# A change to a kernel

A Trainium2 kernel in Tile for eight cores. Each change is traced through the code before it is run; then its result is given, and at the end why.

## The inputs

From the reference program:

~~~python
kernel_name = 'mk_adj_resnorm_d2_adj_r2_677684'
~~~

The reference program's inputs, by name, type and shape, before any split over the cores:

~~~text
x: bfloat16 [4096, 128]
adj: bfloat16 [4096, 4096]
L0_gnn_W1: bfloat16 [128, 128]
L0_gnn_b1: bfloat16 [128]
L0_gnn_W2: bfloat16 [128, 128]
L0_gnn_b2: bfloat16 [128]
L1_gnn_ff0_w: bfloat16 [2, 128, 128]
L1_gnn_ff1_w: bfloat16 [2, 128, 128]
L1_gnn_attn_w: bfloat16 [2, 256]
L1_gnn_g1: bfloat16 [128]
L1_gnn_b1: bfloat16 [128]
L1_gnn_g2: bfloat16 [128]
L1_gnn_b2: bfloat16 [128]
~~~

## The kernel

This version passes the check below. Lines that stand in the diff are not repeated here, as marked.

~~~python
from concourse import mybir
# ... lines 2 to 7 stand in the diff
EPS = 1e-5
BOUND = 30.0
G8 = [list(range(8))]
def input_shard_spec():
    rows = (("core_a", "core_b", "hbm"), None)
# ... lines 13 to 294 stand in the diff
~~~

## The check

Each version is built for the chip and then run in the instruction-level simulator with its race detector on. The run must end, and the outputs must be finite and agree with the reference within bounds. A version can fail by a data race, a semaphore race, a deadlock, NaN or inf, wrong values, a read of memory that it has not written, or a refusal by the build. The simulator fills memory that was never written with NaN and refuses most reads of bytes that still belong to an earlier tile. Tile gives a tile its slot at its first write; tiles of one tag take their slots in the order in which the code first writes them, while other ready work may be reordered; a deadlock over slots is found when the kernel is built.

## Change 1, to the kernel above

~~~diff
--- before.py
+++ after.py
@@ -2,6 +2,7 @@
 import concourse.bass as bass
 from concourse.masks import make_identity
 BF = mybir.dt.bfloat16
+F16 = mybir.dt.float16
 F32 = mybir.dt.float32
 ALU = mybir.AluOpType
 ACTF = mybir.ActivationFunctionType
@@ -13,282 +14,457 @@
     return {"adj": rows, "x": rows}
 def kernel(tc, ins, outs):
     nc = tc.nc
-    out = outs[0]
+    with tc.sbuf_pool(name="sb", bufs=1) as sb, tc.psum_pool(name="ps", bufs=1) as ps:
+        with tc.manual_schedule():
+            body(tc, nc, ins, outs[0], sb, ps)
+def body(tc, nc, ins, out, sb, ps):
     V, S, T, P = nc.vector, nc.scalar, nc.tensor, nc.gpsimd
-    with tc.sbuf_pool(name="sb", bufs=1) as sb, tc.psum_pool(name="ps", bufs=1) as ps:
-        ident = sb.tile([128, 128], BF, name="ident")
-        make_identity(nc, ident[:])
-        identf = sb.tile([128, 128], F32, name="identf")
-        V.tensor_copy(identf[:], ident[:])
-        onesf = sb.tile([128, 128], F32, name="onesf")
-        V.memset(onesf[:], 1.0)
-        one1 = sb.tile([1, 128], BF, name="one1")
-        V.memset(one1[:], 1.0)
-        ceps = sb.tile([128, 1], F32, name="ceps")
-        V.memset(ceps[:], EPS)
-        ceps2 = sb.tile([128, 1], F32, name="ceps2")
-        V.memset(ceps2[:], EPS * EPS)
-        adjv = ins["adj"][:, :].rearrange("(p t) j -> t p j", t=4)
-        A = [sb.tile([128, 4096], BF, tag="big", bufs=4, name=f"A{t}") for t in range(4)]
-        for t in range(4):
-            for q in range(2):
-                nc.sync.dma_start(out=A[t][:, q * 2048:(q + 1) * 2048], in_=adjv[t][:, q * 2048:(q + 1) * 2048])
-        xs = sb.tile([128, 4, 128], BF, name="xs")
-        S.dma_start(out=xs[:], in_=ins["x"][:, :].rearrange("(p t) f -> p t f", t=4))
-        def load(name, src, shape):
-            tl = sb.tile(shape, BF, name=name)
-            S.dma_start(out=tl[:], in_=src)
-            return tl
-        W1 = load("W1", ins["L0_gnn_W1"][:, :], [128, 128])
-        W2 = load("W2", ins["L0_gnn_W2"][:, :], [128, 128])
-        ff0 = load("ff0", ins["L1_gnn_ff0_w"][:, :, :].rearrange("k c f -> c k f"), [128, 2, 128])
-        ff1 = load("ff1", ins["L1_gnn_ff1_w"][:, :, :].rearrange("k c f -> c k f"), [128, 2, 128])
-        cols = sb.tile([128, 9], BF, name="cols")
-        with nc.allow_non_contiguous_dma("small parameter columns"):
-            S.dma_start(out=cols[:, 0:4], in_=ins["L1_gnn_attn_w"][:, :].rearrange("k (s c) -> c (k s)", s=2))
-            for k, nm in enumerate(["L1_gnn_g1", "L1_gnn_b1", "L1_gnn_g2", "L1_gnn_b2", "L0_gnn_b1"]):
-                S.dma_start(out=cols[:, 4 + k:5 + k], in_=ins[nm][:].unsqueeze(1))
-        b2row = load("b2row", ins["L0_gnn_b2"][:].unsqueeze(0), [1, 128])
-        colf = sb.tile([128, 9], F32, name="colf")
-        V.tensor_copy(colf[:], cols[:])
-        g1c, b1c, g2c, b2c, bgc = (colf[:, 4 + k:5 + k] for k in range(5))
-        onesb = sb.tile([128, 128], BF, name="onesb")
-        V.memset(onesb[:], 1.0)
-        b1bc = sb.tile([128, 128], BF, name="b1bc")
-        V.tensor_scalar(b1bc[:], onesb[:], b1c, None, op0=ALU.mult)
-        b2bc = sb.tile([128, 128], BF, name="b2bc")
-        V.tensor_scalar(b2bc[:], onesb[:], b2c, None, op0=ALU.mult)
-        ff1g, ff1T, Wx, VsB = [], [], [], []
-        vd = sb.tile([128, 2], BF, name="vd")
-        kst = sb.tile([128, 4], F32, name="kst")
-        v0 = ps.tile([128, 4], F32, tag="sm", bufs=2, name="v0")
-        for h in range(2):
-            for s_ in range(2):
-                T.matmul(v0[:, 2 * h + s_:2 * h + s_ + 1], lhsT=ff0[:, h, :], rhs=cols[:, 2 * h + s_:2 * h + s_ + 1], start=True, stop=True, skip_group_check=True)
-        v0b = sb.tile([128, 4], BF, name="v0b")
-        V.tensor_copy(v0b[:], v0[:])
-        vg = sb.tile([128, 4], F32, name="vg")
-        V.tensor_scalar(vg[:], v0[:], g1c, None, op0=ALU.mult)
-        V.tensor_copy(vd[:], vg[:].rearrange("p (h s) -> p h s", s=2)[:, :, 1])
-        kps = ps.tile([128, 4], F32, tag="sm", bufs=2, name="kps")
-        T.matmul(kps[:], lhsT=b1bc[:], rhs=v0b[:], start=True, stop=True)
-        V.tensor_copy(kst[:], kps[:])
-        for h in range(2):
-            vb = sb.tile([128, 128], BF, name=f"VsB{h}")
-            V.tensor_scalar(vb[:], onesb[:], vg[:, 2 * h:2 * h + 1], None, op0=ALU.mult)
-            VsB.append(vb)
-            tp = ps.tile([128, 128], BF, tag="sm", bufs=2, name=f"ff0p{h}")
-            T.transpose(tp[:], ff0[:, h, :], ident[:])
-            f0T = sb.tile([128, 128], BF, name=f"f0T{h}")
-            V.tensor_copy(f0T[:], tp[:])
-            f0g = sb.tile([128, 128], F32, name=f"f0g{h}")
-            V.tensor_scalar(f0g[:], tp[:], g1c, None, op0=ALU.mult)
-            sel = sb.tile([128, 128], F32, name=f"sel{h}")
-            V.tensor_scalar(sel[:], onesf[:], identf[:, 127:128], None, op0=ALU.mult)
-            r127 = ps.tile([128, 128], F32, tag="sm", bufs=2, name=f"r127{h}")
-            T.matmul(r127[:], lhsT=sel[:], rhs=f0g[:], start=True, stop=True)
-            wf = sb.tile([128, 128], F32, name=f"wf{h}")
-            V.tensor_tensor(wf[:], f0g[:], r127[:], op=ALU.subtract)
-            bps = ps.tile([128, 128], F32, tag="sm", bufs=2, name=f"bps{h}")
-            T.matmul(bps[:], lhsT=b1bc[:], rhs=f0T[:], start=True, stop=True)
-            wx = sb.tile([128, 129], BF, name=f"wx{h}")
-            V.scalar_tensor_tensor(wx[:, 0:128], bps[:], identf[:, 127:128], wf[:], op0=ALU.mult, op1=ALU.add)
-            V.tensor_copy(wx[:, 128:129], identf[:, 127:128])
-            Wx.append(wx)
-            tp1 = ps.tile([128, 128], BF, tag="sm", bufs=2, name=f"ff1p{h}")
-            T.transpose(tp1[:], ff1[:, h, :], ident[:])
-            f1T = sb.tile([128, 128], BF, name=f"f1T{h}")
-            V.tensor_copy(f1T[:], tp1[:])
-            ff1T.append(f1T)
-            f1g = sb.tile([128, 128], BF, name=f"f1g{h}")
-            V.tensor_scalar(f1g[:], tp1[:], g2c, None, op0=ALU.mult)
-            ff1g.append(f1g)
-        b2p = ps.tile([128, 128], F32, tag="sm", bufs=2, name="b2p")
-        T.matmul(b2p[:], lhsT=one1[:], rhs=b2row[:], start=True, stop=True)
-        xb = sb.tile([128, 4, 128], F32, name="xb")
-        for t in range(4):
-            V.tensor_tensor(xb[:, t, :], xs[:, t, :], b2p[:], op=ALU.add)
-        AT = sb.tile([128, 32, 512], BF, name="AT")
-        rs = sb.tile([128, 4, 2], F32, name="rs")
-        junk = sb.tile([128, 2048], BF, name="junk")
-        dcol = sb.tile([128, 4], F32, name="dcol")
-        DRB = sb.tile([128, 512], F32, name="DRB")
-        xo = sb.tile([128, 4, 128], BF, name="xo")
-        X1 = [sb.tile([128, 8, 128], BF, name=f"X1_{t}") for t in range(4)]
-        X2 = [sb.tile([128, 8, 128], BF, name=f"X2_{t}") for t in range(4)]
-        X3 = [sb.tile([128, 8, 66], F32, name=f"X3_{t}") for t in range(4)]
-        Y = sb.tile([128, 8, 512], BF, name="Y")
-        ev = 0
+    SYNC = mybir.DependencyInfo(mybir.DependencyClass.Sync, mybir.DependencyReason.DATA)
+    def after(inst, dep):
+        tc.add_manual_dep(inst.ins, dep.ins.name, SYNC)
+    def psm(shape, name, dt=F32):
+        return ps.tile(shape, dt, tag="sm", bufs=2, name=name)
+    def ptp(shape, name, dt=F32):
+        return ps.tile(shape, dt, tag="tp", bufs=4, name=name)
+    xs = sb.tile([128, 4, 128], BF, name="xs")
+    S.dma_start(out=xs[:], in_=ins["x"][:, :].rearrange("(p t) f -> p t f", t=4))
+    adjv = ins["adj"][:, :].rearrange("(p t) j -> t p j", t=4)
+    A = [sb.tile([128, 4096], BF, tag="big", bufs=4, name=f"A{t}") for t in range(4)]
+    loads = {}
+    for t in range(4):
+        for q in range(2):
+            loads[t, q] = nc.sync.dma_start(out=A[t][:, q * 2048:(q + 1) * 2048], in_=adjv[t][:, q * 2048:(q + 1) * 2048])
+    def load(name, src, shape):
+        tl = sb.tile(shape, BF, name=name)
+        nc.sync.dma_start(out=tl[:], in_=src)
+        return tl
+    W1 = load("W1", ins["L0_gnn_W1"][:, :], [128, 128])
+    W2 = load("W2", ins["L0_gnn_W2"][:, :], [128, 128])
+    prow = sb.tile([9, 128], BF, name="prow")
+    nc.sync.dma_start(out=prow[0:1, :], in_=ins["L0_gnn_b1"][:].unsqueeze(0))
+    nc.sync.dma_start(out=prow[1:5, :], in_=ins["L1_gnn_attn_w"][:, :].rearrange("k (s c) -> (k s) c", s=2))
+    for k, nm in enumerate(["L1_gnn_g1", "L1_gnn_b1", "L1_gnn_g2", "L1_gnn_b2"]):
+        nc.sync.dma_start(out=prow[5 + k:6 + k, :], in_=ins[nm][:].unsqueeze(0))
+    ff0 = load("ff0", ins["L1_gnn_ff0_w"][:, :, :].rearrange("k c f -> c k f"), [128, 2, 128])
+    ff1 = load("ff1", ins["L1_gnn_ff1_w"][:, :, :].rearrange("k c f -> c k f"), [128, 2, 128])
+    b2b = load("b2b", ins["L0_gnn_b2"][:].unsqueeze(0).broadcast_to([128, 128]), [128, 128])
+    ident = sb.tile([128, 128], BF, name="ident")
+    make_identity(nc, ident[:])
+    S.preload_act_table_set("natural_log_exp_and_others")
+    identf = sb.tile([128, 128], F32, name="identf")
+    V.tensor_copy(identf[:], ident[:])
+    onesf = sb.tile([128, 128], F32, name="onesf")
+    V.memset(onesf[:], 1.0)
+    onesb = sb.tile([128, 128], BF, name="onesb")
+    V.memset(onesb[:], 1.0)
+    ceps = sb.tile([128, 4], F32, name="ceps")
+    V.memset(ceps[:, 0:1], EPS)
+    V.memset(ceps[:, 1:2], EPS * EPS)
+    V.memset(ceps[:, 2:3], 4 * EPS)
+    pid = V.partition_id()
+    nident = sb.tile([128, 128], F16, name="nident")
+    V.tensor_scalar(nident[:], ident[:], -1.0, 1.0, op0=ALU.mult, op1=ALU.add)
+    base = sb.tile([128, 128], F32, name="base")
+    V.tensor_scalar(base[:], identf[:], identf[:, 127:128], None, op0=ALU.subtract)
+    AT = sb.tile([128, 32, 512], BF, name="AT")
+    rs = sb.tile([128, 4, 2], F32, name="rs")
+    junk = sb.tile([128, 2048], BF, name="junk")
+    dcol = sb.tile([128, 4], F32, name="dcol")
+    xo = sb.tile([128, 4, 128], BF, name="xo")
+    X1 = [sb.tile([128, 8, 128], BF, name=f"X1_{t}") for t in range(4)]
+    X2 = [sb.tile([128, 8, 128], BF, name=f"X2_{t}") for t in range(4)]
+    X3 = [sb.tile([128, 8, 66], F32, name=f"X3_{t}") for t in range(4)]
+    Y = sb.tile([128, 8, 512], BF, name="Y")
+    def gather(cc, k, dst, src):
+        inc = cc.remote_dma_broadcast_einops(dst, src, remote_sem=cc.sems[k], repeat="R p f -> S p R f")
+        cc.wait_inc(cc.sems[k], inc, acquire=[dst])
+        return cc.last_trigger
+    zT = ps.tile([128, 512], F32, tag="agg", bufs=2, name="zT")
+    DRB = ps.tile([128, 512], F32, tag="agg", bufs=2, name="DRB")
+    DRS = sb.tile([128, 512], F32, name="DRS")
+    def gcn1(t):
+        if t == 0:
+            for k in range(2):
+                T.matmul(zT[:, k * 128:(k + 1) * 128], lhsT=xo[:, k, :], rhs=ident[:], start=(k == 0), stop=False, skip_group_check=True)
+        if t == 1:
+            for k in range(2, 4):
+                T.matmul(zT[:, k * 128:(k + 1) * 128], lhsT=xo[:, k, :], rhs=ident[:], start=False, stop=False, skip_group_check=True)
+        for r in range(8):
+            T.matmul(zT[:], lhsT=X1[t][:, r, :], rhs=AT[:, t * 8 + r, :], start=False, stop=False, skip_group_check=True)
+    def drb(t):
+        T.matmul(DRB[:, t * 128:(t + 1) * 128], lhsT=onesf[:], rhs=dgs[t][:], start=True, stop=True, skip_group_check=True)
+        S.copy(DRS[:, t * 128:(t + 1) * 128], DRB[:, t * 128:(t + 1) * 128])
+    dgs = []
+    with tc.collective(replica_groups=G8, shared_outs=[x_[:] for x_ in X1], sems=4) as cc:
         for t in range(4):
             Av = A[t][:].rearrange("p (r q s) -> p s r q", r=8, s=4)
-            for q in range(2):
-                V.tensor_scalar(junk[:], A[t][:, q * 2048:(q + 1) * 2048], 1.0, 0.0, op0=ALU.mult, op1=ALU.add, accum_out=rs[:, t, q:q + 1])
-                for sp in range(2):
-                    tp = ps.tile([128, 2, 4, 128], BF, tag="tp", bufs=4, name="tp")
-                    for s_ in range(2):
-                        for r in range(4):
-                            T.transpose(tp[:, s_, r, :], Av[:, sp * 2 + s_, q * 4 + r, :], ident[:])
-                    dst = AT[:].rearrange("p (s r) i -> p s r i", r=8)[:, sp * 2:sp * 2 + 2, q * 4:q * 4 + 4, t * 128:(t + 1) * 128]
-                    if ev % 2 == 0:
-                        V.tensor_copy(dst, tp[:])
-                    else:
-                        S.copy(dst, tp[:])
-                    ev += 1
+            tps = {}
+            def trans(q, sp):
+                tp = ptp([128, 2, 4, 128], "tp", BF)
+                for s_ in range(2):
+                    for r in range(4):
+                        T.transpose(tp[:, s_, r, :], Av[:, sp * 2 + s_, q * 4 + r, :], ident[:])
+                dst = AT[:].rearrange("p (s r) i -> p s r i", r=8)[:, sp * 2:sp * 2 + 2, q * 4:q * 4 + 4, t * 128:(t + 1) * 128]
+                tps[q, sp] = (dst, tp[:])
             deg = sb.tile([128, 1], F32, name=f"deg{t}")
+            dm = sb.tile([128, 1], F32, name=f"dm{t}")
+            gm = sb.tile([128, 1], F32, name=f"gm{t}")
+            trans(0, 0)
+            trans(0, 1)
+            V.tensor_scalar(junk[:], A[t][:, 0:2048], 1.0, 0.0, op0=ALU.mult, op1=ALU.add, accum_out=rs[:, t, 0:1])
+            S.copy(*tps[0, 1])
+            if t == 3:
+                gcn1(1)
+            trans(1, 0)
+            S.copy(*tps[1, 0])
+            trans(1, 1)
+            V.tensor_scalar(junk[:], A[t][:, 2048:4096], 1.0, 0.0, op0=ALU.mult, op1=ALU.add, accum_out=rs[:, t, 1:2])
             V.scalar_tensor_tensor(deg[:], rs[:, t, 0:1], 1.0, rs[:, t, 1:2], op0=ALU.add, op1=ALU.add)
-            dm = sb.tile([128, 1], F32, name=f"dm{t}")
             V.tensor_scalar(dm[:], deg[:], 1e-18, None, op0=ALU.max)
-            gm = sb.tile([128, 1], F32, name=f"gm{t}")
-            V.tensor_scalar(gm[:], deg[:], 0.0, None, op0=ALU.is_gt)
             S.activation(dm[:], dm[:], ACTF.Ln)
             S.activation(dm[:], dm[:], ACTF.Exp, scale=-0.5)
+            S.copy(*tps[1, 1])
+            V.tensor_scalar(gm[:], deg[:], 0.0, None, op0=ALU.is_gt)
+            V.tensor_copy(*tps[0, 0])
             V.tensor_tensor(dcol[:, t:t + 1], dm[:], gm[:], op=ALU.mult)
             V.tensor_scalar(xo[:, t, :], xs[:, t, :], dcol[:, t:t + 1], None, op0=ALU.mult)
-        def gather(cc, k, dst, src):
-            inc = cc.remote_dma_broadcast_einops(dst, src, remote_sem=cc.sems[k], repeat="R p f -> S p R f")
-            cc.wait_inc(cc.sems[k], inc, acquire=[dst])
-        with tc.collective(replica_groups=G8, shared_outs=[x_[:] for x_ in X1], sems=4) as cc:
-            for t in range(4):
-                gather(cc, t, X1[t][:], xo[:, t, :])
-        for t in range(4):
+            trig = gather(cc, t, X1[t][:], xo[:, t, :])
             dg = sb.tile([128, 128], F32, name=f"dg{t}")
-            V.tensor_scalar(dg[:], identf[:], dcol[:, t:t + 1], None, op0=ALU.mult)
-            dp = ps.tile([128, 128], F32, tag="sm", bufs=2, name="dp")
-            T.matmul(dp[:], lhsT=onesf[:], rhs=dg[:], start=True, stop=True)
-            S.copy(DRB[:, t * 128:(t + 1) * 128], dp[:])
-        zT = ps.tile([128, 512], F32, tag="agg", bufs=2, name="zT")
-        for t in range(4):
-            T.matmul(zT[:, t * 128:(t + 1) * 128], lhsT=xo[:, t, :], rhs=ident[:], start=(t == 0), stop=False, skip_group_check=True)
-        for t in range(4):
-            for r in range(8):
-                T.matmul(zT[:], lhsT=X1[t][:, r, :], rhs=AT[:, t * 8 + r, :], start=False, stop=(t == 3 and r == 7), skip_group_check=True)
-        zs = sb.tile([128, 512], BF, name="zs")
-        V.tensor_tensor(zs[:], zT[:], DRB[:], op=ALU.mult)
-        hp = ps.tile([128, 512], F32, tag="sm", bufs=2, name="hp")
-        T.matmul(hp[:], lhsT=W1[:], rhs=zs[:], start=True, stop=True)
-        h1 = sb.tile([128, 512], BF, name="h1")
-        S.activation(h1[:], hp[:], ACTF.Relu, bias=bgc)
-        y2 = sb.tile([128, 4, 128], BF, name="y2")
-        for t in range(4):
-            yp = ps.tile([128, 128], F32, tag="sm", bufs=2, name="yp")
-            T.matmul(yp[:], lhsT=h1[:, t * 128:(t + 1) * 128], rhs=W2[:], start=True, stop=True)
-            V.tensor_scalar(y2[:, t, :], yp[:], dcol[:, t:t + 1], None, op0=ALU.mult)
-        with tc.collective(replica_groups=G8, shared_outs=[x_[:] for x_ in X2], sems=4) as cc:
-            for t in range(4):
-                gather(cc, t, X2[t][:], y2[:, t, :])
-        MK = [sb.tile([128, 8, 512], BF, tag="big", bufs=4, name=f"MK{t}") for t in range(4)]
-        pid = V.partition_id()
-        for t in range(4):
-            for k in range(2):
-                V.tensor_scalar(MK[t][:, k * 4:(k + 1) * 4, :], AT[:, t * 8 + k * 4:t * 8 + (k + 1) * 4, :], 0.0, None, op0=ALU.is_gt)
-            sl = MK[t][:, bass.ds(pid, 1), t * 128:(t + 1) * 128]
+            P.tensor_scalar(dg[:], identf[:], dcol[:, t:t + 1], None, op0=ALU.mult)
+            dgs.append(dg)
+            if t == 0:
+                after(loads[2, 1], trig)
+            if t == 1:
+                after(loads[3, 1], trig)
+            if t == 2:
+                for k in range(2):
+                    drb(k)
+                gcn1(0)
+    MK = {}
+    def masks(t):
+        add = t % 2 == 0
+        MK[t] = sb.tile([128, 8, 512], F16 if add else BF, tag="big", bufs=4, name=f"MK{t}")
+        for k in range(2):
+            src = AT[:, t * 8 + k * 4:t * 8 + (k + 1) * 4, :]
+            if add:
+                V.tensor_scalar(MK[t][:, k * 4:(k + 1) * 4, :], src, 0.0, -60000.0, op0=ALU.is_le, op1=ALU.mult)
+            else:
+                V.tensor_scalar(MK[t][:, k * 4:(k + 1) * 4, :], src, 0.0, None, op0=ALU.is_gt)
+        sl = MK[t][:, bass.ds(pid, 1), t * 128:(t + 1) * 128]
+        if add:
+            V.tensor_tensor(sl, sl, nident[:].unsqueeze(1), op=ALU.mult)
+        else:
             V.tensor_tensor(sl, sl, ident[:].unsqueeze(1), op=ALU.max)
-        o2 = [ps.tile([128, 128], F32, tag="tp", bufs=4, name=f"o2_{t}") for t in range(4)]
+    ctp = psm([128, 16], "ctp", BF)
+    T.transpose(ctp[:, 0:9], prow[:], ident[0:9, 0:9])
+    colf = sb.tile([128, 9], F32, name="colf")
+    S.copy(colf[:], ctp[:, 0:9])
+    cols = sb.tile([128, 4], BF, name="cols")
+    S.copy(cols[:], ctp[:, 1:5])
+    bgc = colf[:, 0:1]
+    g1c, b1c, g2c, b2c = (colf[:, 5 + k:6 + k] for k in range(4))
+    gcn1(2)
+    drb(2)
+    drb(3)
+    masks(0)
+    masks(1)
+    L = sb.tile([128, 128], BF, name="L")
+    P.tensor_scalar(L[:], base[:], g1c, None, op0=ALU.mult)
+    P.tensor_copy(L[:, 127:128], b1c)
+    b2bc = sb.tile([128, 128], BF, name="b2bc")
+    P.tensor_scalar(b2bc[:], onesb[:], b2c, None, op0=ALU.mult)
+    b1bc = sb.tile([128, 128], BF, name="b1bc")
+    P.tensor_scalar(b1bc[:], onesb[:], b1c, None, op0=ALU.mult)
+    y2 = sb.tile([128, 4, 128], BF, name="y2")
+    zs = [sb.tile([128, 128], BF, name=f"zs{i}") for i in range(4)]
+    h1 = [sb.tile([128, 128], BF, name=f"h1{i}") for i in range(4)]
+    yps = {}
+    def bl(i):
+        return slice(i * 128, (i + 1) * 128)
+    def g1m(i):
+        for r in range(8):
+            T.matmul(zT[:, bl(i)], lhsT=X1[3][:, r, :], rhs=AT[:, 24 + r, bl(i)], start=False, stop=(r == 7), skip_group_check=True)
+        V.tensor_tensor(zs[i][:], zT[:, bl(i)], DRS[:, bl(i)], op=ALU.mult)
+    def g1w1(i):
+        hp = psm([128, 128], "hp")
+        T.matmul(hp[:], lhsT=W1[:], rhs=zs[i][:], start=True, stop=True)
+        S.activation(h1[i][:], hp[:], ACTF.Relu, bias=bgc)
+    def g1w2(i):
+        yp = psm([128, 128], "yp")
+        T.matmul(yp[:], lhsT=h1[i][:], rhs=W2[:], start=True, stop=True)
+        V.tensor_scalar(y2[:, i, :], yp[:], dcol[:, i:i + 1], None, op0=ALU.mult)
+        gather(cc, i, X2[i][:], y2[:, i, :])
+    with tc.collective(replica_groups=G8, shared_outs=[x_[:] for x_ in X2], sems=4) as cc:
+        g1m(0)
+        g1m(1)
+        g1w1(0)
+        g1m(2)
+        g1w2(0)
+        g1w1(1)
+        g1m(3)
+        g1w2(1)
+        g1w1(2)
+        g1w2(2)
+        g1w1(3)
+        g1w2(3)
+    xb = sb.tile([128, 4, 128], F32, name="xb")
+    P.tensor_tensor(xb[:], xs[:], b2b[:].unsqueeze(1).broadcast_to([128, 4, 128]), op=ALU.add)
+    v0 = psm([128, 4], "v0")
+    for h in range(2):
+        for s_ in range(2):
+            T.matmul(v0[:, 2 * h + s_:2 * h + s_ + 1], lhsT=ff0[:, h, :], rhs=cols[:, 2 * h + s_:2 * h + s_ + 1], start=True, stop=True, skip_group_check=True)
+    v0b = sb.tile([128, 4], BF, name="v0b")
+    V.tensor_copy(v0b[:], v0[:])
+    vg = sb.tile([128, 4], F32, name="vg")
+    V.tensor_scalar(vg[:], v0[:], g1c, None, op0=ALU.mult)
+    vd = sb.tile([128, 2], BF, name="vd")
+    V.tensor_copy(vd[:], vg[:].rearrange("p (h s) -> p h s", s=2)[:, :, 1])
+    kps = psm([128, 4], "kps")
+    T.matmul(kps[:], lhsT=b1bc[:], rhs=v0b[:], start=True, stop=True)
+    kst = sb.tile([128, 4], F32, name="kst")
+    VsB = []
+    for h in range(2):
+        vb = sb.tile([128, 128], BF, name=f"VsB{h}")
+        V.tensor_scalar(vb[:], onesb[:], vg[:, 2 * h:2 * h + 1], None, op0=ALU.mult)
+        VsB.append(vb)
+    V.tensor_copy(kst[:], kps[:])
+    masks(2)
+    masks(3)
+    f0T, f1T, ff1g, Wx = [], [], [], []
+    for h in range(2):
+        tp = psm([128, 128], f"ff0p{h}", BF)
+        T.transpose(tp[:], ff0[:, h, :], ident[:])
+        f = sb.tile([128, 128], BF, name=f"f0T{h}")
+        S.copy(f[:], tp[:])
+        f0T.append(f)
+        tp1 = psm([128, 128], f"ff1p{h}", BF)
+        T.transpose(tp1[:], ff1[:, h, :], ident[:])
+        f = sb.tile([128, 128], BF, name=f"f1T{h}")
+        S.copy(f[:], tp1[:])
+        f1T.append(f)
+        f = sb.tile([128, 128], BF, name=f"f1g{h}")
+        S.activation(f[:], tp1[:], ACTF.Copy, scale=g2c)
+        ff1g.append(f)
+    for h in range(2):
+        wp = psm([128, 128], f"wp{h}")
+        T.matmul(wp[:], lhsT=L[:], rhs=f0T[h][:], start=True, stop=True)
+        wx = sb.tile([128, 129], BF, name=f"wx{h}")
+        S.copy(wx[:, 0:128], wp[:])
+        P.tensor_copy(wx[:, 128:129], ident[:, 127:128])
+        Wx.append(wx)
+    def stats(src, name):
+        st = sb.tile([128, V.BN_STATS_DIM], F32, name="st_" + name)
+        V.bn_stats(st[:], src)
+        mv = sb.tile([128, V.BN_AGGR_DIM], F32, name="mv_" + name)
+        V.bn_aggr(mv[:], st[:])
+        return mv
+    def rstd(mv, name, bias, scale=1.0):
+        ra = sb.tile([128, 1], F32, name=name)
+        S.activation(ra[:], mv[:, 1:2], ACTF.Ln, scale=scale, bias=bias)
+        S.activation(ra[:], ra[:], ACTF.Exp, scale=-0.5)
+        return ra
+    o2 = [ptp([128, 128], f"o2_{t}") for t in range(4)]
+    x1 = sb.tile([128, 4, 128], F32, name="x1")
+    xe = sb.tile([128, 4, 66], F32, name="xe")
+    xeb = xe[:].bitcast(BF)
+    xhT = sb.tile([128, 512], BF, name="xhT")
+    v_, mv_, rb_ = {}, {}, {}
+    def g2(t, i):
+        for r in range(8):
+            T.matmul(o2[i][:], lhsT=AT[:, t * 8 + r, bl(i)], rhs=X2[t][:, r, :], start=False, stop=(t == 3 and r == 7))
+    def ln_a(i):
+        v_[i] = sb.tile([128, 128], F32, name=f"v{i}")
+        V.scalar_tensor_tensor(v_[i][:], o2[i][:], dcol[:, i:i + 1], xb[:, i, :], op0=ALU.mult, op1=ALU.add)
+        mv_[i] = stats(v_[i][:], f"l1{i}")
+        ra = rstd(mv_[i], f"ra{i}", ceps[:, 1:2], 1.0 + EPS)
+        V.tensor_scalar(xeb[:, i, 0:128], v_[i][:], mv_[i][:, 0:1], ra[:], op0=ALU.subtract, op1=ALU.mult)
+    def ln_b(i):
+        tp = psm([128, 128], "xtp", BF)
+        T.transpose(tp[:], xeb[:, i, 0:128], ident[:])
+        S.copy(xhT[:, bl(i)], tp[:])
+        P.memset(xeb[:, i, 127:128], 1.0)
+    def ln_c(i):
+        tps = psm([128, 2], "tps")
+        T.matmul(tps[:], lhsT=xhT[:, bl(i)], rhs=vd[:], start=True, stop=True)
+        V.tensor_tensor(xe[:, i, 64:66], tps[:], kst[:].rearrange("p (h s) -> p h s", s=2)[:, :, 1], op=ALU.add)
+        gather(cc, i, X3[i][:], xe[:, i, :])
+    for i in range(4):
+        T.matmul(o2[i][:], lhsT=ident[:], rhs=y2[:, i, :], start=True, stop=False)
+    for i in range(4):
+        g2(0, i)
+    with tc.collective(replica_groups=G8, shared_outs=[x_[:] for x_ in X3], sems=4) as cc:
         for i in range(4):
-            T.matmul(o2[i][:], lhsT=ident[:], rhs=y2[:, i, :], start=True, stop=False)
-        for t in range(4):
-            for i in range(4):
-                for r in range(8):
-                    T.matmul(o2[i][:], lhsT=AT[:, t * 8 + r, i * 128:(i + 1) * 128], rhs=X2[t][:, r, :], start=False, stop=(t == 3 and r == 7))
-        x1 = sb.tile([128, 4, 128], F32, name="x1")
-        xh = sb.tile([128, 4, 128], BF, name="xh")
-        xe = sb.tile([128, 4, 66], F32, name="xe")
-        xeb = xe[:].bitcast(BF)
-        xhT = sb.tile([128, 512], BF, name="xhT")
-        def stats(src, name):
-            st = sb.tile([128, V.BN_STATS_DIM], F32, name="st_" + name)
-            V.bn_stats(st[:], src)
-            mv = sb.tile([128, V.BN_AGGR_DIM], F32, name="mv_" + name)
-            V.bn_aggr(mv[:], st[:])
-            return mv
-        for i in range(4):
-            v = sb.tile([128, 128], F32, name=f"v{i}")
-            V.scalar_tensor_tensor(v[:], o2[i][:], dcol[:, i:i + 1], xb[:, i, :], op0=ALU.mult, op1=ALU.add)
-            mv = stats(v[:], f"l1{i}")
-            ra = sb.tile([128, 1], F32, name=f"ra{i}")
-            S.activation(ra[:], mv[:, 1:2], ACTF.Ln, scale=1.0 + EPS, bias=ceps2[:])
-            S.activation(ra[:], ra[:], ACTF.Exp, scale=-0.5)
-            rb = sb.tile([128, 1], F32, name=f"rb{i}")
-            S.activation(rb[:], mv[:, 1:2], ACTF.Ln, bias=ceps[:])
-            S.activation(rb[:], rb[:], ACTF.Exp, scale=-0.5)
-            V.tensor_scalar(xh[:, i, :], v[:], mv[:, 0:1], ra[:], op0=ALU.subtract, op1=ALU.mult)
-            V.tensor_scalar(x1[:, i, :], v[:], mv[:, 0:1], rb[:], op0=ALU.subtract, op1=ALU.mult)
-            V.tensor_copy(xeb[:, i, 0:127], xh[:, i, 0:127])
-            V.memset(xeb[:, i, 127:128], 1.0)
-            tp = ps.tile([128, 128], BF, tag="sm", bufs=2, name="xtp")
-            T.transpose(tp[:], xh[:, i, :], ident[:])
-            S.copy(xhT[:, i * 128:(i + 1) * 128], tp[:])
-            tps = ps.tile([128, 2], F32, tag="sm", bufs=2, name="tps")
-            T.matmul(tps[:], lhsT=xhT[:, i * 128:(i + 1) * 128], rhs=vd[:], start=True, stop=True)
-            V.tensor_tensor(xe[:, i, 64:66], tps[:], kst[:].rearrange("p (h s) -> p h s", s=2)[:, :, 1], op=ALU.add)
-        with tc.collective(replica_groups=G8, shared_outs=[x_[:] for x_ in X3], sems=4) as cc:
-            for t in range(4):
-                gather(cc, t, X3[t][:], xe[:, t, :])
-        R = []
+            g2(1, i)
+            if i:
+                ln_b(i - 1)
+            g2(2, i)
+            if i:
+                ln_c(i - 1)
+            g2(3, i)
+            ln_a(i)
+        ln_b(3)
+        ln_c(3)
+        SH, R = [], []
         for h in range(2):
-            sp_ = ps.tile([128, 512], F32, tag="sm", bufs=2, name="sps")
+            sp_ = psm([128, 512], "sps")
             T.matmul(sp_[:], lhsT=VsB[h][:], rhs=xhT[:], start=True, stop=True)
-            sm = sb.tile([128, 512], F32, name=f"sm{h}")
-            V.tensor_scalar(sm[:], sp_[:], kst[:, 2 * h:2 * h + 1], BOUND, op0=ALU.add, op1=ALU.min)
+            sh = sb.tile([128, 512], F16, name=f"sh{h}")
+            V.tensor_scalar(sh[:], sp_[:], kst[:, 2 * h:2 * h + 1], BOUND, op0=ALU.add, op1=ALU.min)
+            SH.append(sh)
             rr = sb.tile([128, 512], BF, name=f"rr{h}")
-            S.activation(rr[:], sm[:], ACTF.Exp, scale=0.99)
+            S.activation(rr[:], sh[:], ACTF.Exp, scale=0.99)
             R.append(rr)
-        agg = [ps.tile([128, 512], F32, tag="agg", bufs=2, name=f"agg{h}") for h in range(2)]
-        for t in range(4):
-            tv = X3[t][:, :, 64:66]
-            ve = sb.tile([128, 8, 2], F32, name=f"ve{t}")
-            S.activation(ve[:], tv, ACTF.Exp)
-            ce = sb.tile([128, 8, 2], F32, name=f"ce{t}")
-            S.activation(ce[:], tv, ACTF.Exp, scale=-0.99)
-            for r in range(8):
-                w = sb.tile([128, 2, 512], BF, tag="w", bufs=4, name="w")
-                for h in range(2):
-                    V.tensor_scalar(w[:, h, :], R[h][:], ce[:, r, h:h + 1], ve[:, r, h:h + 1], op0=ALU.max, op1=ALU.mult)
-                wm = sb.tile([128, 2, 512], BF, tag="wm", bufs=4, name="wm")
-                V.tensor_tensor(wm[:], w[:], MK[t][:, r, :].unsqueeze(1).broadcast_to([128, 2, 512]), op=ALU.mult)
-                for h in range(2):
-                    T.matmul(agg[h][:], lhsT=X3[t][:, r, 0:64].bitcast(BF), rhs=wm[:, h, :], start=(t == 0 and r == 0), stop=(t == 3 and r == 7))
-        aggs = []
-        for h in range(2):
-            a_ = sb.tile([128, 512], BF, name=f"aggs{h}")
-            S.copy(a_[:], agg[h][:])
-            aggs.append(a_)
-        yo = sb.tile([128, 4, 128], BF, name="yo")
-        for i in range(4):
-            q = ps.tile([128, 2, 128], F32, tag="tp", bufs=4, name="q")
-            for h in range(2):
-                ap = ps.tile([128, 129], F32, tag="sm", bufs=2, name="ap")
-                T.matmul(ap[:], lhsT=aggs[h][:, i * 128:(i + 1) * 128], rhs=Wx[h][:], start=True, stop=True)
-                rec = sb.tile([128, 1], F32, name=f"rec{i}{h}")
-                V.reciprocal(rec[:], ap[:, 128:129])
-                v2 = sb.tile([128, 128], F32, name=f"v2{i}{h}")
-                V.scalar_tensor_tensor(v2[:], ap[:, 0:128], rec[:], x1[:, i, :], op0=ALU.mult, op1=ALU.add)
-                mv = stats(v2[:], f"l2{i}{h}")
-                ra = sb.tile([128, 1], F32, name=f"rc{i}{h}")
-                S.activation(ra[:], mv[:, 1:2], ACTF.Ln, bias=ceps[:])
-                S.activation(ra[:], ra[:], ACTF.Exp, scale=-0.5)
-                xn2 = sb.tile([128, 128], BF, name=f"xn2{i}{h}")
-                V.tensor_scalar(xn2[:], v2[:], mv[:, 0:1], ra[:], op0=ALU.subtract, op1=ALU.mult)
-                tp = ps.tile([128, 128], BF, tag="sm", bufs=2, name="x2tp")
-                T.transpose(tp[:], xn2[:], ident[:])
-                x2T = sb.tile([128, 128], BF, name=f"x2T{i}{h}")
-                S.copy(x2T[:], tp[:])
-                T.matmul(q[:, h, :], lhsT=x2T[:], rhs=ff1g[h][:], start=(h == 0), stop=False, skip_group_check=True)
-                T.matmul(q[:, h, :], lhsT=b2bc[:], rhs=ff1T[h][:], start=False, stop=True, skip_group_check=True)
-            en = sb.tile([128, 2, 128], F32, name=f"en{i}")
-            V.tensor_scalar(en[:], q[:], 0.0, None, op0=ALU.min)
-            S.activation(en[:], en[:], ACTF.Exp)
-            el = sb.tile([128, 2, 128], F32, name=f"el{i}")
-            V.scalar_tensor_tensor(el[:], q[:], 0.0, en[:], op0=ALU.max, op1=ALU.add)
-            es = sb.tile([128, 128], F32, name=f"es{i}")
-            V.tensor_tensor(es[:], el[:, 0, :], el[:, 1, :], op=ALU.add)
-            v3 = sb.tile([128, 128], F32, name=f"v3{i}")
-            V.scalar_tensor_tensor(v3[:], es[:], 0.5, x1[:, i, :], op0=ALU.mult, op1=ALU.add)
-            mv = stats(v3[:], f"l3{i}")
-            ra = sb.tile([128, 1], F32, name=f"rd{i}")
-            S.activation(ra[:], mv[:, 1:2], ACTF.Ln, bias=ceps[:])
-            S.activation(ra[:], ra[:], ACTF.Exp, scale=-0.5)
-            V.tensor_scalar(yo[:, i, :], v3[:], mv[:, 0:1], ra[:], op0=ALU.subtract, op1=ALU.mult)
-        with tc.collective(replica_groups=G8, shared_outs=[Y[:]], sems=1) as cc:
-            gather(cc, 0, Y[:], yo[:].rearrange("p t f -> p (t f)"))
-        nc.sync.dma_start(out=out[:, :].rearrange("(r p t) f -> p r (t f)", r=8, t=4), in_=Y[:])
+    ve, ce, nt = {}, {}, {}
+    def prep(t):
+        tv = X3[t][:, :, 64:66]
+        if t % 2 == 0:
+            nt[t] = sb.tile([128, 8, 2], F32, name=f"nt{t}")
+            V.tensor_scalar(nt[t][:], tv, -1.0, None, op0=ALU.mult)
+        else:
+            ve[t] = sb.tile([128, 8, 2], F32, name=f"ve{t}")
+            S.activation(ve[t][:], tv, ACTF.Exp)
+            ce[t] = sb.tile([128, 8, 2], F32, name=f"ce{t}")
+            S.activation(ce[t][:], tv, ACTF.Exp, scale=-0.99)
+    agg = [ps.tile([128, 512], F32, tag="agg", bufs=2, name=f"agg{h}") for h in range(2)]
+    nmm = [0, 0]
+    def mm(h, t, r, w):
+        T.matmul(agg[h][:], lhsT=X3[t][:, r, 0:64].bitcast(BF), rhs=w, start=(nmm[h] == 0), stop=(nmm[h] == 31))
+        nmm[h] += 1
+    def unit_e(h, k):
+        t, r0 = 2 * (k // 2), 4 * (k % 2)
+        z = sb.tile([128, 4, 512], F16, tag="z", bufs=4, name="z")
+        for j in range(4):
+            V.tensor_scalar(z[:, j, :], SH[h][:], nt[t][:, r0 + j, h:h + 1], None, op0=ALU.max)
+        P.dma_start(out=z[:], in_=MK[t][:, r0:r0 + 4, :], accum_op=ALU.add)
+        return (h, t, r0, z)
+    def unit_e2(e):
+        h, t, r0, z = e
+        we = sb.tile([128, 4, 512], BF, tag="we", bufs=2, name="we")
+        for j in range(4):
+            S.activation(we[:, j, :], z[:, j, :], ACTF.Exp, scale=0.99, bias=X3[t][:, r0 + j, 64 + h:65 + h])
+            mm(h, t, r0 + j, we[:, j, :])
+    def unit_t(h, k, pool):
+        t, r0 = 1 + 2 * (k // 4), 2 * (k % 4)
+        w = sb.tile([128, 2, 512], BF, tag="w", bufs=4, name="w")
+        for j in range(2):
+            V.tensor_scalar(w[:, j, :], R[h][:], ce[t][:, r0 + j, h:h + 1], ve[t][:, r0 + j, h:h + 1], op0=ALU.max, op1=ALU.mult)
+        wm = sb.tile([128, 2, 512], BF, tag="wm", bufs=4, name="wm")
+        (P if pool else V).tensor_tensor(wm[:], w[:], MK[t][:, r0:r0 + 2, :], op=ALU.mult)
+        return (h, t, r0, wm)
+    def unit_t2(u):
+        h, t, r0, wm = u
+        for j in range(2):
+            mm(h, t, r0 + j, wm[:, j, :])
+    for t in range(4):
+        prep(t)
+    e = {}
+    u = {}
+    def E(h, k):
+        e[h, k] = unit_e(h, k)
+    def F(h, k):
+        unit_e2(e[h, k])
+    def TT(h, k, pool=False):
+        u[h, k] = unit_t(h, k, pool)
+    def M(h, k):
+        unit_t2(u[h, k])
+    E(0, 0); E(0, 1)
+    TT(0, 0, True); TT(0, 1); M(0, 1)
+    E(0, 2)
+    F(0, 0)
+    TT(0, 2, True); TT(0, 3); M(0, 0); M(0, 3)
+    E(0, 3)
+    F(0, 1)
+    TT(0, 4, True); TT(0, 5); M(0, 2); M(0, 5)
+    E(1, 0)
+    F(0, 2)
+    TT(0, 6, True); TT(0, 7); M(0, 4); M(0, 7)
+    E(1, 1)
+    F(0, 3)
+    TT(1, 0, True); TT(1, 1); M(0, 6); M(1, 1)
+    acc = sb.tile([128, 4, 128], F32, name="acc")
+    yo = sb.tile([128, 4, 128], BF, name="yo")
+    o = {}
+    def out_a(h, i):
+        a_ = sb.tile([128, 128], BF, name=f"aggs{h}{i}")
+        S.copy(a_[:], agg[h][:, bl(i)])
+        ap = ptp([128, 129], "ap")
+        T.matmul(ap[:], lhsT=a_[:], rhs=Wx[h][:], start=True, stop=True)
+        rec = sb.tile([128, 1], F32, name=f"rec{i}{h}")
+        V.reciprocal(rec[:], ap[:, 128:129])
+        v2 = sb.tile([128, 128], F32, name=f"v2{i}{h}")
+        V.scalar_tensor_tensor(v2[:], ap[:, 0:128], rec[:], x1[:, i, :], op0=ALU.mult, op1=ALU.add)
+        mv = stats(v2[:], f"l2{i}{h}")
+        ra = rstd(mv, f"rc{i}{h}", ceps[:, 0:1])
+        o[h, i] = (v2, mv, ra)
+    def out_b(h, i):
+        v2, mv, ra = o[h, i]
+        xn2 = sb.tile([128, 128], BF, name=f"xn2{i}{h}")
+        V.tensor_scalar(xn2[:], v2[:], mv[:, 0:1], ra[:], op0=ALU.subtract, op1=ALU.mult)
+        tp = psm([128, 128], "x2tp", BF)
+        T.transpose(tp[:], xn2[:], ident[:])
+        x2T = sb.tile([128, 128], BF, name=f"x2T{i}{h}")
+        S.copy(x2T[:], tp[:])
+        q = ptp([128, 128], "q")
+        T.matmul(q[:], lhsT=b2bc[:], rhs=f1T[h][:], start=True, stop=False)
+        T.matmul(q[:], lhsT=x2T[:], rhs=ff1g[h][:], start=False, stop=True)
+        en = sb.tile([128, 128], F32, name=f"en{i}{h}")
+        S.activation(en[:], q[:], ACTF.Exp)
+        o[h, i] = (q, en)
+    def out_c(h, i):
+        q, en = o[h, i]
+        el = sb.tile([128, 128], F32, name=f"el{i}{h}")
+        if h == 0:
+            V.scalar_tensor_tensor(el[:], q[:], 0.0, acc[:, i, :], op0=ALU.max, op1=ALU.add)
+            V.scalar_tensor_tensor(acc[:, i, :], en[:], 1.0, el[:], op0=ALU.min, op1=ALU.add)
+            return
+        V.scalar_tensor_tensor(el[:], q[:], 0.0, acc[:, i, :], op0=ALU.max, op1=ALU.add)
+        v3 = sb.tile([128, 128], F32, name=f"v3{i}")
+        V.scalar_tensor_tensor(v3[:], en[:], 1.0, el[:], op0=ALU.min, op1=ALU.add)
+        mv = stats(v3[:], f"l3{i}")
+        o[h, i] = (v3, mv, rstd(mv, f"rd{i}", ceps[:, 2:3]))
+    def out_d(i):
+        v3, mv, ra = o[1, i]
+        V.tensor_scalar(yo[:, i, :], v3[:], mv[:, 0:1], ra[:], op0=ALU.subtract, op1=ALU.mult)
+    for i in range(4):
+        rb = rstd(mv_[i], f"rb{i}", ceps[:, 0:1])
+        V.tensor_scalar(x1[:, i, :], v_[i][:], mv_[i][:, 0:1], rb[:], op0=ALU.subtract, op1=ALU.mult)
+    P.tensor_scalar(acc[:], x1[:], 2.0, None, op0=ALU.mult)
+    E(1, 2)
+    F(1, 0)
+    TT(1, 2, True); TT(1, 3); M(1, 0); M(1, 3)
+    for i in range(4):
+        out_a(0, i)
+    E(1, 3)
+    F(1, 1)
+    TT(1, 4, True); TT(1, 5); M(1, 2); M(1, 5)
+    for i in range(4):
+        out_b(0, i)
+    F(1, 2)
+    TT(1, 6, True); TT(1, 7); M(1, 4); M(1, 7)
+    for i in range(4):
+        out_c(0, i)
+    F(1, 3)
+    M(1, 6)
+    Yv = Y[:].rearrange("p r (t f) -> p r t f", t=4)
+    ov = out[:, :].rearrange("(r p t) f -> p r (t f)", r=8, t=4)
+    with tc.collective(replica_groups=G8, shared_outs=[Y[:]], sems=2) as cc:
+        out_a(1, 0)
+        out_a(1, 1)
+        out_b(1, 0)
+        out_a(1, 2)
+        out_b(1, 1)
+        out_a(1, 3)
+        out_b(1, 2)
+        out_c(1, 0)
+        out_b(1, 3)
+        out_c(1, 1)
+        out_d(0)
+        out_c(1, 2)
+        out_d(1)
+        gather(cc, 0, Y[:, :, 0:256], yo[:, 0:2, :].rearrange("p t f -> p (t f)"))
+        out_c(1, 3)
+        out_d(2)
+        out_d(3)
+        gather(cc, 1, Y[:, :, 256:512], yo[:, 2:4, :].rearrange("p t f -> p (t f)"))
+    nc.sync.dma_start(out=ov[:, :, 0:256], in_=Y[:, :, 0:256])
+    nc.sync.dma_start(out=ov[:, :, 256:512], in_=Y[:, :, 256:512])
~~~

### Trace

1. The diff, hunk by hunk.
   - `F16` is added.
   - The body moves into `body(...)` under `tc.manual_schedule()`.
   - Loads: adjacency and parameters go to `nc.sync`, `xs` to the ACT queue. `after(loads[2, 1], trig)` and `after(loads[3, 1], trig)` add edges.
   - PSUM tags: `sm` 2, `tp` 4, `agg` 2. `zT` and `DRB` take the `agg` slots, later `agg0` and `agg1`.
   - The transpose loop now holds the first gathers and calls `gcn1(0)`, `gcn1(1)` and `drb`.
   - The first layer is finished per 128-column block (`g1m`, `g1w1`, `g1w2`).
   - Masks become additive F16 for even t and 0/1 BF for odd t, in tag `big`.
   - Second aggregation, LN and X3 gathers are interleaved.
   - Attention is split into `unit_e` (accumulating DMA) and `unit_t`.
   - The output is split into `out_a` to `out_d`, with two gathers into `Y`.

2. PSUM space. 2 + 4 + 2 = 8 banks. The largest tiles, among them `tp` (2·4·128·2 = 2048 bytes) and `zT` (512·4 = 2048 bytes), take one bank each. It fits exactly.

3. Load edges. Can `loads[2, 1]` wait for something that waits for it? Its `trig` is gather 0, which needs `xo[:, 0, :]`, hence `dcol`, `rs[:, 0, :]`, `A[0]` and `xs`. `A[0]` comes from loads ahead on the sync queue, and `xs` from the ACT queue. `loads[3, 1]` waits for gather 1, which needs `A[1]`, also ahead. The data graph has no cycle. How the builder orders an edge to a later-traced instruction is not printed, so it carries only a small risk.

4. Transpose loop, `tp` slots. Trip t=0 takes four tiles: (0,0), (0,1), (1,0), (1,1). ACT evacuates three and DVE `V.tensor_copy(*tps[0, 0])` the first. Trip t=1 needs the first slot again, and that DVE copy waits only on transposes already issued. No slot cycle arises.

5. What a trip writes into `AT`. The destination is `[:, sp * 2:sp * 2 + 2, q * 4:q * 4 + 4, t * 128:(t + 1) * 128]`, where the first two indices form s*8+r. Over its four (q, sp) pairs, trip t fills all 32 planes, but only columns t·128 to t·128+127. Trip 0 fills 0–127, trip 2 fills 256–383, trip 3 fills 384–511. `AT` is a fresh tile with no memset; nothing else writes it.

6. What `gcn1` reads. Its line is `T.matmul(zT[:], lhsT=X1[t][:, r, :], rhs=AT[:, t * 8 + r, :], ...)`. Here t selects the plane group s, not the column block, and the operand spans all 512 columns. So each call needs every trip finished for its eight planes.

7. When it is called. `if t == 2:` sits inside `for t in range(4)`, after that trip's gather, and runs `drb(0)`, `drb(1)` and `gcn1(0)`. At that point the code has written columns 0–383 only. The first matmul reads `AT[:, 0, 0:512]`, and columns 384–511 have no writer yet. Could later writes be ordered before it? A dependency taken from access history lets the read see earlier writes; the trip-3 copies into those bytes come later and are ordered after the read. Moreover, trip 3's transposes follow `gcn1(0)` in the TensorE instruction order, and the Trainium skill's TensorE page says matmuls start and complete in program order. The trip-3 copies cannot land before this matmul unless the traced order is undone.

8. The same at trip 3. `if t == 3: gcn1(1)` comes after `S.copy(*tps[0, 1])` and before `trans(1, 0)`. It reads planes 8 to 15. Those belong to s=1, which is in sp=0; for trip 3 their copies are `V.tensor_copy(*tps[0, 0])` (r 0–3) and `S.copy(*tps[1, 0])` (r 4–7), both traced later. Columns 384–511 are missing again. `gcn1(2)`, after the loop, sees a complete `AT`, as does `g1m`.

9. Does the partial result get repaired? The unwritten columns hold NaN in the simulator, and `zT[:, 384:512]` accumulates them. Could the identity matmul for k=3 reset it? It has `start=False`, and its bits were set by the wide matmul, so it adds. `g1m(3)` also adds. Block 3 would carry NaN into `zs[3]`, then through the X2 gather everywhere. The read itself precedes all of this.

10. `zT` bits otherwise. k=0 has `start=True` and clears the bank's bits; k=1 and the first wide matmul overwrite where bits are clear; k=2 and 3 then accumulate. `drb` uses `start=True` per block in the other bank; only bits are cleared, and the copied blocks keep their data. This part is consistent.

11. Remaining pools. `z` has 4 slots: at `E(1, 0)` the fifth tile reuses that of `E(0, 0)`, whose `F(0, 0)` is earlier. `wm` has 4: `TT(0, 4)` reuses that of `TT(0, 1)`, consumed by `M(0, 1)` earlier. In the output, `q` for (1,2) can take the slot of `ap` (1,2), already read by `v2`. Even a wait for `q` (1,0) would end, since DVE reaches `out_c(1, 0)` without needing `q` (1,2).

12. Operand rules. The accumulating DMA is issued by `P.dma_start(... accum_op=ALU.add)`, both sides F16; the Trainium skill's DMA page reserves accumulation for GpSimd. The `P.` compute calls use SBUF operands, such as `colf`, `base`, `xs`, `b2b`, `w`, `MK`. None touches PSUM. The minus 60000 constant is within F16.

13. Value checks. Odd t uses max(R, ce)·ve times a mask; even t uses exp(0.99·(max(sh, −t)+mask)+t), the same expression. `acc` starts at 2·x1 and the last LN uses 4·EPS, matching a doubled input; the ELU shift is a constant that mean subtraction removes.

14. Weighing. The premature full-width read in `gcn1(0)` is certain on the printed order, ahead of any output. The load edges are a lesser, unproven risk of a build deadlock. The forecast is a read of never-written `AT` columns 384–511, met first at the t=2 call; NaN spreading is its consequence.

Verdict before the run: it reads memory that it has not written, or goes out of bounds (chance of passing: 4 in 100).

### Result

The version read memory that it had not written, or went out of bounds.

~~~text
concourse.bass_interp.WorkerFailure: Worker process crashed during simulation: 1 (exit code 1), 3 (exit code 1), 5 (exit code 1), 6 (exit code 1), 7 (exit code 1), 8 (exit code 1)
Worker 1 raised RuntimeError: Attempt to read data for sbuf tensor AT_155 (id: 24) accessed memory that's partially uninitialized
(The other workers' errors are in this exception's `raised`, and on stderr.)
~~~

## Trying a fix

Steps 5 to 8 found it: worker 1's `AT_155` is `AT`, read at columns 384-511. The same slip hits `xo[:, 3, :]`, read by `gcn1(1)` before trip 3 writes it. Splitting both operands by column block keeps the early matmuls.

~~~diff
--- before.py
+++ after.py
@@ -83,13 +83,10 @@
     DRB = ps.tile([128, 512], F32, tag="agg", bufs=2, name="DRB")
     DRS = sb.tile([128, 512], F32, name="DRS")
-    def gcn1(t):
+    def gcn1(t, lo, hi):
         if t == 0:
-            for k in range(2):
+            for k in range(lo, hi):
                 T.matmul(zT[:, k * 128:(k + 1) * 128], lhsT=xo[:, k, :], rhs=ident[:], start=(k == 0), stop=False, skip_group_check=True)
-        if t == 1:
-            for k in range(2, 4):
-                T.matmul(zT[:, k * 128:(k + 1) * 128], lhsT=xo[:, k, :], rhs=ident[:], start=False, stop=False, skip_group_check=True)
         for r in range(8):
-            T.matmul(zT[:], lhsT=X1[t][:, r, :], rhs=AT[:, t * 8 + r, :], start=False, stop=False, skip_group_check=True)
+            T.matmul(zT[:, lo * 128:hi * 128], lhsT=X1[t][:, r, :], rhs=AT[:, t * 8 + r, lo * 128:hi * 128], start=False, stop=False, skip_group_check=True)
     def drb(t):
         T.matmul(DRB[:, t * 128:(t + 1) * 128], lhsT=onesf[:], rhs=dgs[t][:], start=True, stop=True, skip_group_check=True)
@@ -115,5 +112,5 @@
             S.copy(*tps[0, 1])
             if t == 3:
-                gcn1(1)
+                gcn1(1, 0, 3)
             trans(1, 0)
             S.copy(*tps[1, 0])
@@ -140,5 +137,5 @@
                 for k in range(2):
                     drb(k)
-                gcn1(0)
+                gcn1(0, 0, 3)
     MK = {}
     def masks(t):
@@ -164,5 +161,7 @@
     bgc = colf[:, 0:1]
     g1c, b1c, g2c, b2c = (colf[:, 5 + k:6 + k] for k in range(4))
-    gcn1(2)
+    gcn1(0, 3, 4)
+    gcn1(1, 3, 4)
+    gcn1(2, 0, 4)
     drb(2)
     drb(3)
~~~

Inside the loop the calls read only columns 0-383 and `xo` blocks 0-2, all written by trips 0 to 2. Block 3 follows trip 3. Its identity matmul has `start=False` on bits that block 0's start cleared, so it overwrites, and every block still gets each plane once. The space in PSUM is unchanged. What remains is a later fault in the attention or output stages that this crash hid. Chance of passing: 79 in 100.

The patched version passed the check.

The run confirms that the split ends the refused read and that no further fault stops the check; the patched version was not run on a chip. It cures the fault: the early calls keep blocks 0 to 2. What it gives up is the early start of block 3, at 16 more matmul instructions. The `xo` half was not tested alone, since no run had stopped there. Moving both calls whole behind the loop should also mend it (not run), but gives up the early matmuls of blocks 0 to 2 as well.

## Why change 1 failed

The rule is the checker's, stated in the message: for these matmuls, no read of unwritten bytes. For a matmul such as these, it applies to each operand over the whole slice that the instruction names. Before the change, the transpose loop finished all of `AT` and `xo` before the first layer's first matmul, so full-width operands were safe.

A chip would be harmed too (not run): block 3 would sum whatever `AT` and `xo` held there, and nothing later recomputes it.

The trace in hindsight. The forecast was right, with the right cause. Steps 5 to 7 decided it.

Step 7's "The first matmul" is loose, since `gcn1(0)` first issues two identity matmuls, which read `xo` and not `AT`. One omission: steps 9 and 10 treat the k=3 identity matmul only for its bits, although its `lhsT=xo[:, k, :]` is unwritten when `gcn1(1)` runs. The patched version issues it in `gcn1(0, 3, 4)`, after the loop.

The doubt in step 3 about how the builder takes the load edges is settled: the failing version reached simulation, and the patched version passes with those edges. Step 9's NaN spread was not reached, since the read was refused.

To carry over. When consumers move into the loop that fills their operand, compare the slice each call reads with the slices finished by that trip, separately for every operand, since a loop may fill all planes but only one column block.
